# Edge MLP, summing by node and ten propagation steps on a graph

A Trainium2 kernel in raw Bass, and a series of changes to it. Each change is traced through the code, then its result is given.

The kernel walks 196 batches of 512 edges: SP loads indices and destination windows, GpSimd gathers table rows, the tensor engine runs a three-layer MLP with one-hot matmuls, and the scalar engine evacuates PSUM. The Vector engine builds the one-hots and adds each batch's sums into `sT` and its edge counts into `C`, while source counts build up in the PSUM tile `DEG`. If a flag shows that a batch spans too many nodes, a slower general path ordered mainly by one semaphore, `turns`, replaces the fast one. Afterwards the count matrix is copied block by block into `stage`, transposed through PSUM and written back into `C` for the propagation steps. Semaphores order everything between the engines, and small buffers alternate by batch or block.

## The inputs

The reference program's inputs, by name, type and shape:

~~~text
x: float32 [3125, 32]
src: int32 [100000]
dst: int32 [100000]
edge_attr_4: float32 [100000, 4]
L0_gnn_W1: float32 [64, 64]
L0_gnn_b1: float32 [64]
L0_gnn_W2: float32 [64, 128]
L0_gnn_b2: float32 [128]
L0_gnn_W3: float32 [128, 64]
L0_gnn_b3: float32 [64]
L0_gnn_W4: float32 [64, 32]
L0_gnn_b4: float32 [32]
~~~

## The kernel

This version passes the check below. Parts that the changes do not touch are left out, as marked.

~~~python
import numpy as np
import concourse.bass as bass
from concourse import mybir
from contextlib import ExitStack
F32 = mybir.dt.float32
BF16 = mybir.dt.bfloat16
F16 = mybir.dt.float16
I32 = mybir.dt.int32
I16 = mybir.dt.int16
ALU = mybir.AluOpType
ACT = mybir.ActivationFunctionType
AX = mybir.AxisListType
NODES, EDGES, FEAT, HID, HID2 = 3125, 100000, 32, 64, 128
P = 128
BLOCKS = -(-NODES // P)
LASTN = NODES - (BLOCKS - 1) * P
HI = BLOCKS
TILES = 4
BATCH = TILES * P
BATCHES = -(-EDGES // BATCH)
TAIL = EDGES - (BATCHES - 1) * BATCH
GB = BATCHES - P
SPAN = 64
PSPAN = 20
PWIN, PARTS = 32, 3
PCOLS = PSPAN * HI
SLOTS = 4
PROWS = PARTS * PWIN
PAD_DST = 4095
CCOLS = -(-(NODES + PSPAN) * HI // 2) * 2
SCOLS = BLOCKS * P
ITERS, ALPHA, BETA = 10, 0.1, 0.9
GAMMA = float(np.float32(BETA ** ITERS + ALPHA * sum(BETA ** i for i in range(ITERS))))
EPS = 1e-5
CHUNK = 512
CHUNKS = -(-NODES // CHUNK)
SCANS = 4
SCAN = -(-NODES * BLOCKS // ((ITERS - 2) * SCANS) // 2) * 2
assert SCAN * (ITERS - 2) * SCANS <= CCOLS
def build(nc, x, src, dst, W1, b1, W2, b2, W3, b3, W4, b4, out):
    V, A, T, G = nc.vector, nc.scalar, nc.tensor, nc.gpsimd
    ctx = ExitStack()
    with ctx:
        def sb(name, shape, dt):
            return ctx.enter_context(nc.sbuf_tensor(name, shape, dt))
        def sem(name):
            return ctx.enter_context(nc.semaphore(name))
        def dram(name, shape, dt):
            return nc.dram_tensor(name, shape, dt, kind="Internal").ap()
        TABC = 8
# ... lines 51 to 59 left out
        C = sb("C", [P, CCOLS], BF16)
# ... lines 61 to 82 left out
            def __init__(self, ap):
                self.ap, self.at = ap, 0
            def take(self, n):
                self.at += n
                assert self.at <= self.ap.shape[1], (self.at, self.ap.shape)
                return self.ap[:, self.at - n:self.at]
# ... lines 89 to 119 left out
        TMPF = r.at
# ... lines 121 to 126 left out
        TAILF = SCOLS + 9 * 1024
# ... lines 128 to 130 left out
        def batches(dt):
            return r.take(2 * BATCH).bitcast(dt).rearrange("p (c e) -> p c e", c=2)
# ... lines 133 to 151 left out
        bmx = r.take(2)
        pfl = r.take(4)
        tabN = r.take(2 * TABC).bitcast(I32).rearrange("p (c k) -> p c k", c=2)
        psum = ctx.enter_context(nc.psum_tensor("psum", [P, 8, 512], F32))
        banks = [psum[:, n, :] for n in range(8)]
        H1, H2, H3, CP = banks[0:2], banks[2], banks[3], banks[6:8]
        SEG, DEG = psum[:, 4, 0:SPAN], psum[:, 5, 0:HI]
        key_f = key[:, :, :].rearrange("p g j -> p (g j)")
        deg, droot, dinv, c1, cf = (key_f[:, n * BLOCKS:(n + 1) * BLOCKS] for n in range(5))
        s_edges, s_x, s_w, s_pads, s_const = (sem(n) for n in ("s_edges", "s_x", "s_w", "s_pads", "s_const"))
        s_dve = sem("s_dve")
        s_var, s_std = sem("s_var"), sem("s_std")
        s_h, s_wpq, s_h3one = sem("s_h"), sem("s_wpq"), sem("s_h3one")
# ... lines 165 to 179 left out
        h1_done, h1_out = sem("h1_done"), sem("h1_out")
        h2_done, h2_out, h3_done, h3_out = sem("h2_done"), sem("h2_out"), sem("h3_done"), sem("h3_out")
        seg_done, seg_added = sem("seg_done"), sem("seg_added")
        s_gen, flag_set, turns, edges_done = sem("s_gen"), sem("flag_set"), sem("turns"), sem("edges_done")
        scanned, s_max, s_max2, flag2_set, turns2 = sem("scanned"), sem("s_max"), sem("s_max2"), sem("flag2_set"), sem("turns2")
        s_x1pad, s_x1, s_res, s_out, s_out2 = sem("s_x1pad"), sem("s_x1"), sem("s_res"), sem("s_out"), sem("s_out2")
        staged, turned, turn_a, turn_d = sem("staged"), sem("turned"), sem("turn_a"), sem("turn_d")
        m_done, m_read, ones_set = sem("m_done"), sem("m_read"), sem("ones_set")
        v2, sd2, dmx, sdd = sem("v2"), sem("sd2"), sem("dmx"), sem("sdd")
        y_set, o_done, o_out, r_done, y_made = sem("y_set"), sem("o_done"), sem("o_out"), sem("r_done"), sem("y_made")
        y_step, gathers_begun = sem("y_step"), sem("gathers_begun")
        y2_step, landed_gen = sem("y2_step"), sem("landed_gen")
        landed_y = [sem(f"landed_y{k}") for k in range(3)]
        NP, NW, NC = (-(-NODES // n) for n in (PWIN, SPAN, PSPAN))
        LOADS = 3 * 16
        PSTEP, SSTEP, CSTEP = 16 + 3, 4, 4
        P_AT = LOADS + 2
        MLP_AT = P_AT + NP * PSTEP
        S_AT = MLP_AT + 6
        K_AT = S_AT + NW * SSTEP
        C_AT = K_AT + 8
        TURNS = C_AT + NC * CSTEP
        GCOL = 13
        Y_LOADS = 2 * 16
        YT_AT = Y_LOADS + 4
        YTURNS = YT_AT + 2 * TILES
        PASS = 16 + 1 + BATCHES * YTURNS + 1
        def general(e, body_fast, body_general):
            e.wait_ge(flag_set, 1)
            wide_batches = e.value_load(flags[0:1, 0:1], min_val=0, max_val=1)
            with e.If(wide_batches < 1):
                body_fast()
            with e.Else():
                body_general()
        SPLIT = [(0, 5), (5, 10), (10, 18), (18, HI)]
        TD = 2 * 5
        psum_b = psum[:, :, :].bitcast(BF16)
        bankb = [b[:, :].bitcast(BF16) for b in banks]
        MB = 15
        def later(i, n):
            return not (isinstance(i, int) and i < n)
        def turned_cols(w, lo, n):
            return C[:, bass.ds(w * NODES + lo, n)]
        FILLS = [("hT", n) for n in range(7)] + [("src", c) for c in range(2)] + [("pq", n) for n in range(7)] + \
                [(a, c) for a in ("rel", "lo", "hi", "key", "dcol") for c in range(2)]
        PQ_DONE = FILLS.index(("pq", 6)) + 1
        SRC_DONE = FILLS.index(("src", 1)) + 1
        PRE = len(FILLS)
        NAT = {"src": srcf, "lo": floF, "hi": fhi, "key": keyF, "rel": relF, "dcol": dclF}
        def groups(n):
            return range(4 * n, min(4 * n + 4, BLOCKS))
        def part(n, k):
            return pq[:, :, 4 * n:4 * n + len(groups(n)), k, :]
        def by_half(buf, k):
            return buf.rearrange("p (b h f) -> p h b f", h=2, f=HID)[:, :, 0:k, :]
        block = ctx.enter_context(nc.Block())
        @block.sync
        def _(sp):
# ... lines 238 to 248 left out
            sp.dma_start(dst_d[P:BATCHES, :], dN[0:GB, 1, :]).then_inc(s_gen, 16)
            sp.wait_ge(s_keyN, 1)
            sp.dma_start(rel_d[0:P, :], relN[:, 0, :]).then_inc(s_rel, 16)
            sp.dma_start(rel_d[P:BATCHES, :], relN[0:GB, 1, :]).then_inc(s_rel, 16)
            sp.dma_start(tab_d[0:P, :], tabN[:, 0, :]).then_inc(s_tabw, 16)
            sp.dma_start(tab_d[P:BATCHES, :], tabN[0:GB, 1, :]).then_inc(s_tabw, 16)
            sp.wait_ge(s_evac, SRC_DONE)
            sp.dma_start(idx_d, idxt[:, :, :].rearrange("p g j -> p (g j)")).then_inc(s_tables, 16)
            sp.wait_ge(s_tabw, 32)
            sp.dma_start(tab[:, :], tab_d.rearrange("g c -> (g c)").rearrange("(o n) -> o n", o=1)).then_inc(s_tab, 16)
            sp.wait_ge(s_pq1, 7)
            sp.wait_ge(s_pq2, 7)
            for h, table in ((1, q_tab), (0, p_tab)):
                sp.dma_start(table.rearrange("(b p) c -> p b c", p=P), pq[:, h, :, :, :].rearrange("p b k f -> p b (k f)")).then_inc(s_tables, 16)
            sp.wait_ge(s_evac, PRE)
            sp.dma_start(dcol_d, dcolt[:, :, :].rearrange("p g j -> p (g j)")).then_inc(s_dcol, 16)
            sp.wait_ge(s_tab, 16)
            sp.wait_ge(s_rel, 32)
            sp.wait_ge(s_tables, 16 * 3)
            def load(i, s, q, gathered):
                if gathered is not None:
                    sp.wait_ge(landed[q], gathered)
                sp.dma_start(idx[:, q, :], idx_d[:, bass.ds(TILES * i, TILES)]).then_inc(idx_loaded[q], 16)
                base = [sp.value_load(tab[0:1, bass.ds(TABC * i + 4 + u, 1)], min_val=0, max_val=NODES - 1) for u in range(2)]
                if later(i, 2):
                    sp.wait_ge(ohT_made, i - 1)
                sp.dma_start(relb[:, s, :], rel_d[bass.ds(i, 1), :].rearrange("o e -> (o e)").partition_broadcast(PROWS)).then_inc(rel_loaded[s], 16)
                if later(i, 2):
                    sp.wait_ge(h1_done, i - 1)
                for u in range(2):
                    sp.dma_start(pw[:, s, u, :], p_tab[bass.ds(base[u], PWIN), :].rearrange("r (k f) -> k r f", k=PARTS)).then_inc(pw_loaded[s], 16)
            def edges():
                for i in range(SLOTS):
                    load(i, i % 2, i, None)
                with sp.Fori(1, BATCHES // SLOTS) as m:
                    for q in range(SLOTS):
                        load(SLOTS * m + q, q % 2, q, 64 * m)
            def edges_general():
                sp.wait_ge(s_gen, 32)
                sp.wait_ge(s_dcol, 16)
                with sp.Fori(0, BATCHES) as i:
                    at = i * TURNS + 1
                    sp.wait_ge(turns, at)
                    sp.dma_start(idx[:, 0, :], idx_d[:, bass.ds(TILES * i, TILES)]).then_inc(turns, 16)
                    sp.wait_ge(turns, at + 16)
                    sp.dma_start(gidx[:, 1, :], dcol_d[:, bass.ds(TILES * i, TILES)]).then_inc(turns, 16)
                    sp.wait_ge(turns, at + 32)
                    sp.dma_start(grow, dst_d[bass.ds(i, 1), :].rearrange("o e -> (o e)").partition_broadcast(PROWS)).then_inc(turns, 16)
                    with sp.Fori(0, NP) as w:
                        sp.wait_ge(turns, at + P_AT + w * PSTEP)
                        sp.dma_start(pw[:, 0, 0, :], p_tab[bass.ds(w * PWIN, PWIN), :].rearrange("r (k f) -> k r f", k=PARTS)).then_inc(turns, 16)
            general(sp, edges, edges_general)
            sp.wait_ge(s_x1pad, 1)
            sp.dma_start(x1[:, 0:BLOCKS - 1, :], xv).then_inc(s_x1, 16)
            sp.dma_start(x1[0:LASTN, BLOCKS - 1, :], x[(BLOCKS - 1) * P:NODES, :]).then_inc(s_x1, 16)
            sp.wait_ge(s_max, 1)
            sp.dma_start(max_d.rearrange("(n o) -> n o", o=1), roff[:, 0:1]).then_inc(s_max2, 16)
# ... lines 306 to 332 left out
        def _(g):
            G.iota(iota_c[:, :], [[1, PCOLS]], base=0, channel_multiplier=0, allow_small_or_imprecise_dtypes=True).then_inc(s_const, 1)
            G.iota(iota_l[:, :], [[1, P]], base=0, channel_multiplier=0, allow_small_or_imprecise_dtypes=True).then_inc(s_const, 1)
            G.iota(iota_s[:, :], [[1, SPAN]], base=0, channel_multiplier=0, allow_small_or_imprecise_dtypes=True).then_inc(s_const, 1)
            G.iota(pcol[:, :], [[1, 1]], base=0, channel_multiplier=1, allow_small_or_imprecise_dtypes=True).then_inc(s_const, 1)
            for k in range(PARTS):
                g.wait_ge(s_const, 4 + k)
                G.iota(pmod[k * PWIN:(k + 1) * PWIN, :], [[1, 1]], base=0, channel_multiplier=1, allow_small_or_imprecise_dtypes=True).then_inc(s_const, 1)
            g.wait_ge(s_const, 7)
            G.memset(ident[:, :], 0.0).then_inc(s_const, 1)
# ... lines 343 to 347 left out
            G.memset(C[:, 0:T0].bitcast(F32), 0.0).then_inc(s_clear0, 1)
            g.wait_ge(s_evac, 7)
            G.memset(sT[0:HID + 1, :], 0.0).then_inc(s_clear, 1)
            g.wait_ge(s_evac, PQ_DONE)
            G.memset(C[:, T0:T0 + 2 * SCOLS].bitcast(F32), 0.0).then_inc(s_clear, 1)
            g.wait_ge(s_tables, 16 * 3)
            def gather(i, q, loads):
                g.wait_ge(idx_loaded[q], loads)
                if later(i, SLOTS):
                    g.wait_ge(h1_done, i - SLOTS + 1)
                g.sem_inc(gathers_begun, 1)
                for j in range(TILES):
                    G.indirect_dma_start(out=gat[:, q, j, :, :].rearrange("p k f -> p (k f)"), out_offset=None, in_=q_tab,
                                         in_offset=bass.IndirectOffsetOnAxis(ap=idx[:, q, j:j + 1], axis=0)).then_inc(landed[q], 16)
            def edges():
                for i in range(SLOTS):
                    gather(i, i, 16)
                with g.Fori(1, BATCHES // SLOTS) as m:
                    for q in range(SLOTS):
                        gather(SLOTS * m + q, q, 16 * m + 16)
            def edges_general():
                with g.Fori(0, BATCHES) as i:
                    g.wait_ge(turns, i * TURNS + 1 + 48)
                    g.sem_inc(gathers_begun, 1)
                    for j in range(TILES):
                        G.indirect_dma_start(out=gat[:, 0, j, :, :].rearrange("p k f -> p (k f)"), out_offset=None, in_=q_tab,
                                             in_offset=bass.IndirectOffsetOnAxis(ap=idx[:, 0, j:j + 1], axis=0)).then_inc(landed_gen, 16)
            general(g, edges, edges_general)
            g.wait_ge(flag2_set, 1)
            large = g.value_load(flags[0:1, 1:2], min_val=0, max_val=1)
            with g.If(large > 0):
                def gather_y(t, k):
                    with g.Fori(0, BATCHES) as i:
                        g.wait_ge(turns2, t * PASS + 17 + i * YTURNS + 1 + 32)
                        g.sem_inc(gathers_begun, 1)
                        for j in range(TILES):
                            G.indirect_dma_start(out=ygat[:, j * FEAT:(j + 1) * FEAT], out_offset=None, in_=y_tab,
                                                 in_offset=bass.IndirectOffsetOnAxis(ap=gidx[:, 1, j:j + 1], axis=0)).then_inc(landed_y[k], 16)
                gather_y(0, 0)
                with g.Fori(0, (ITERS - 1) // 3) as m:
# ... lines 388 to 404 left out
            def second_part(n):
                k = len(groups(n))
                act.wait_ge(s_pqr, n + 1)
                A.activation(part(n, 1), by_half(pqr[:, n % 2, :], k), ACT.Copy).then_inc(s_pq1, 1)
# ... lines 409 to 426 left out
            def stage1(i, s):
                act.wait_ge(h1_done, i + 1)
                if later(i, 1):
                    act.wait_ge(h2_done, i)
                A.activation(h1s, H1[s][0:HID, :], ACT.Relu).then_inc(h1_out, 1)
            def stage2(i):
                act.wait_ge(h2_done, i + 1)
                if later(i, 1):
                    act.wait_ge(h3_done, i)
                A.activation(h2s, H2, ACT.Relu, bias=b2c[:, 0:1]).then_inc(h2_out, 1)
            def stage3(i):
                act.wait_ge(h3_done, i + 1)
                if later(i, 1):
                    act.wait_ge(seg_done, i)
                A.activation(h3s[:, :, 0:HID], H3[:, 0:TILES * HID].rearrange("p (j f) -> p j f", f=HID), ACT.Relu).then_inc(h3_out, 1)
            def counts_out(i, u):
                act.wait_ge(cp_done[u], i + 1)
                if later(i, 1):
                    act.wait_ge(cp_added[u], i)
                A.activation(cst[:, u, :], CP[u][:, 0:PCOLS], ACT.Copy).then_inc(cst_made[u], 1)
            def step(i, s):
                stage1(i, s)
                if later(i, 1):
                    stage3(i - 1)
                counts_out(i, 0)
                stage2(i)
                counts_out(i, 1)
            def edges():
                step(0, 0)
                step(1, 1)
                with act.Fori(1, BATCHES // 2) as m:
                    step(2 * m, 0)
                    step(2 * m + 1, 1)
                stage3(BATCHES - 1)
            def edges_general():
                with act.Fori(0, BATCHES) as i:
                    at = i * TURNS + 1 + MLP_AT
                    act.wait_ge(turns, at)
                    A.activation(h1s, H1[0][0:HID, :], ACT.Relu).then_inc(turns, 1)
                    act.wait_ge(turns, at + 2)
                    A.activation(h2s, H2, ACT.Relu, bias=b2c[:, 0:1]).then_inc(turns, 1)
                    act.wait_ge(turns, at + 4)
                    A.activation(h3s[:, :, 0:HID], H3[:, 0:TILES * HID].rearrange("p (j f) -> p j f", f=HID), ACT.Relu).then_inc(turns, 1)
# ... lines 470 to 475 left out
            def turn_out(w, s, k):
                act.wait_ge(turned, w + 1)
                for f in (2, 3):
                    lo, hi = SPLIT[f][0] * P, min(SPLIT[f][1] * P, NODES)
                    ins = A.activation(turned_cols(w, lo, hi - lo)[0:k, :], bankb[4 * s + f][0:k, 0:hi - lo], ACT.Copy)
                ins.then_inc(turn_a, 1)
# ... lines 482 to 489 left out
            def chunk_out(t, n, par):
                q = CHUNKS * t + n
                w = min(CHUNK, NODES - n * CHUNK)
                act.wait_ge(o_done, q + 1)
                if not isinstance(t, int) or q >= 2:
                    act.wait_ge(r_done, q - 1)
                A.activation(osb[par][:, 0:w], banks[par][0:3 * FEAT, 0:w], ACT.Copy).then_inc(o_out, 1)
# ... lines 497 to 511 left out
        def _(dve):
            chain = [0]
            def link(ins):
                chain[0] += 1
                ins.then_inc(s_dve, 1)
                dve.wait_ge(s_dve, chain[0])
            def wide(ap):
                return ap.unsqueeze(2).to_broadcast([P, ap.shape[1], FEAT])
            def center(xin, xc, sq):
                link(V.tensor_reduce(stats[:, 0, :], xin, AX.X, ALU.add))
                link(V.tensor_scalar(stats[:, 1, :], stats[:, 0, :], 1.0 / FEAT, None, ALU.mult))
                link(V.tensor_tensor(xc, xin, wide(stats[:, 1, :]), ALU.subtract))
                link(V.tensor_tensor(sq, xc, xc, ALU.mult))
                link(V.tensor_reduce(stats[:, 0, :], sq, AX.X, ALU.add))
            V.memset(x_sb[:, BLOCKS - 1, :], 0.0).then_inc(s_pads, 1)
            V.memset(dN[:, 1, :], PAD_DST).then_inc(s_pads, 1)
            V.memset(sN[:, 1, :], SCOLS - 1).then_inc(s_pads, 1)
            V.memset(ones1[:, :], 1.0).then_inc(s_h3one, 1)
            V.memset(hT[FEAT:FEAT + 1, :], 1.0).then_inc(s_h3one, 1)
            V.memset(wpq[FEAT:FEAT + 1, HID:2 * HID], 0.0).then_inc(s_h3one, 1)
            V.memset(w4s[:, FEAT:FEAT + 1], 0.0).then_inc(s_h3one, 1)
            V.memset(b3f, 0.0).then_inc(s_b3, 1)
            V.memset(ones3[:, :], 1.0).then_inc(s_h3one, 1)
# ... lines 535 to 537 left out
            center(x_sb, xc, sq)
            V.tensor_scalar(stats[:, 1, :], stats[:, 0, :], 1.0 / FEAT, EPS, ALU.mult, ALU.add).then_inc(s_var, 1)
            dve.wait_ge(s_w, 16 * 12)
            V.tensor_tensor(wpq[0:FEAT, 0:HID], wpq[0:FEAT, 0:HID], w1b[:, :], ALU.subtract).then_inc(s_wpq, 1)
# ... lines 542 to 545 left out
            dve.wait_ge(s_edges, 96)
            V.tensor_copy(srcf[:, :, :], sN).then_inc(s_idxN, 1)
            d4 = dN.rearrange("p c (u e) -> p (c u) e", u=2)
            link(V.tensor_reduce(pmn[:, :], d4, AX.X, ALU.min))
# ... lines 550 to 562 left out
            link(V.tensor_scalar(pfl[:, :], pmx[:, :], float(PSPAN), None, ALU.is_ge))
            link(V.tensor_scalar(bmx[:, :], bmx[:, :], float(SPAN), None, ALU.is_ge))
            fl = pfl[:, :].rearrange("p (c u) -> p c u", u=2)
            link(V.memset(tabN[:, :, :], 0))
            link(V.tensor_tensor(bmx[:, :], bmx[:, :], fl[:, :, 0], ALU.max))
            link(V.tensor_tensor(tabN[:, :, 3], bmx[:, :], fl[:, :, 1], ALU.max))
            link(V.tensor_copy(tabN[:, :, 0], bmn[:, :]))
            link(V.tensor_copy(tabN[:, :, 4:6], pn))
            V.tensor_scalar(tabN[:, :, 1:3], pn, float(HI), None, ALU.mult).then_inc(s_keyN, 1)
            def third_part(n):
                k = len(groups(n))
                dve.wait_ge(s_pq1, n + 1)
                V.tensor_tensor(part(n, 2), by_half(pqr[:, n % 2, :], k), part(n, 1), ALU.subtract).then_inc(s_pq2, 1)
            for n in range(7):
                k = len(groups(n))
# ... lines 578 to 585 left out
            dve.wait_ge(s_tab, 16)
            V.tensor_reduce(flags[:, 0:1], tab[:, :].rearrange("o (g c) -> o g c", c=TABC)[:, :, 3], AX.X, ALU.max).then_inc(flag_set, 1)
            for c in range(2):
                link(V.tensor_scalar(relF[:, c, :], dN[:, c, :], bmn[:, c:c + 1], None, ALU.subtract))
# ... lines 590 to 611 left out
            V.memset(h3s[:, :, HID:HID + 1], 1.0).then_inc(s_h3one, 1)
            def onehots_p(i, s, loads):
                dve.wait_ge(rel_loaded[s], loads)
                if later(i, 2):
                    dve.wait_ge(h1_done, i - 1)
                V.tensor_scalar(ohT[:, s, :], relb[:, s, :], pmod[0:PROWS, 0:1], None, ALU.is_equal).then_inc(ohT_made, 1)
            def onehots_s(i, s):
                if later(i, 2):
                    dve.wait_ge(seg_done, i - 1)
                V.tensor_tensor(ohS[:, s, :, :], iota_s[:, :].unsqueeze(1).to_broadcast([P, TILES, SPAN]),
                                relcol[:, bass.ds(i, 1), :].rearrange("p o j -> p (o j)").unsqueeze(2).to_broadcast([P, TILES, SPAN]),
                                ALU.is_equal).then_inc(ohS_made, 1)
            def onehots_lo(i, s):
                if later(i, 2):
                    dve.wait_ge(cp_done[1], i - 1)
                V.tensor_tensor(ohL[:, s, :, :], iota_l[:, :].unsqueeze(1).to_broadcast([P, TILES, P]),
                                locol[:, bass.ds(i, 1), :].rearrange("p o j -> p (o j)").unsqueeze(2).to_broadcast([P, TILES, P]),
                                ALU.is_equal)
                V.tensor_tensor(ohH[:, s, :, :], iota_l[:, 0:HI].unsqueeze(1).to_broadcast([P, TILES, HI]),
                                hicol[:, bass.ds(i, 1), :].rearrange("p o j -> p (o j)").unsqueeze(2).to_broadcast([P, TILES, HI]),
                                ALU.is_equal)
            def onehots_c(i, s):
                kcol = key[:, bass.ds(i, 1), :].rearrange("p o j -> p (o j)")
                for j in range(TILES):
                    ins = V.tensor_scalar(ohC[:, s, j, :], iota_c[:, :], kcol[:, j:j + 1], None, ALU.is_equal)
                    if j % 2:
                        ins.then_inc(ohC_made[j // 2], 1)
            def value(i, col, top):
                return dve.value_load(tab[0:1, bass.ds(TABC * i + col, 1)], min_val=0, max_val=top)
            def add_count(i, u, base):
                dve.wait_ge(cst_made[u], i + 1)
                if later(i, 1) or u:
                    dve.wait_ge(cp_added[1 - u], i + u)
                w = C[:, bass.ds(base, PCOLS)]
                V.tensor_tensor(w, cst[:, u, :], w, ALU.add).then_inc(cp_added[u], 1)
            def add_sums(i, base):
                dve.wait_ge(seg_done, i + 1)
                if later(i, 1):
                    dve.wait_ge(seg_added, i)
                w = sT[0:HID + 1, bass.ds(base, SPAN)]
                V.tensor_tensor(w, SEG[0:HID + 1, :], w, ALU.add).then_inc(seg_added, 1)
            def cleared():
                dve.wait_ge(s_clear, 4)
                dve.wait_ge(s_clear0, 1)
            def step(i, s, loads):
                ahead = loads is not None
                base = [value(i - 1, 1 + u, (NODES - 1) * HI) for u in range(2)] if later(i, 1) else None
                sums = value(i - 2, 0, NODES - 1) if later(i, 2) else None
                if ahead:
                    onehots_p(i + 1, 1 - s, loads)
                if sums is not None:
                    add_sums(i - 2, sums)
                if base:
                    add_count(i - 1, 0, base[0])
                if ahead:
                    onehots_lo(i + 1, 1 - s)
                if base:
                    add_count(i - 1, 1, base[1])
                if ahead:
                    onehots_c(i + 1, 1 - s)
                if ahead:
                    onehots_s(i + 1, 1 - s)
            def edges():
                onehots_p(0, 0, 16)
                onehots_lo(0, 0)
                onehots_c(0, 0)
                onehots_s(0, 0)
                cleared()
                for i in range(3):
                    step(i, i % 2, 16 * ((i + 1) // 2 + 1))
                with dve.Fori(1, BATCHES // 2 - 1) as m:
                    step(2 * m + 1, 1, 16 * m + 32)
                    step(2 * m + 2, 0, 16 * m + 32)
                step(BATCHES - 1, 1, None)
                base = [value(BATCHES - 1, 1 + u, (NODES - 1) * HI) for u in range(2)]
                for u in range(2):
                    add_count(BATCHES - 1, u, base[u])
                for b in (BATCHES - 2, BATCHES - 1):
                    add_sums(b, value(b, 0, NODES - 1))
                dve.wait_ge(cp_added[1], BATCHES)
                dve.wait_ge(seg_added, BATCHES)
            def edges_general():
                cleared()
                wcol = ohS[0:PROWS, 1, 0, 0:1]
                with dve.Fori(0, BATCHES) as i:
                    at = i * TURNS + 1
                    dve.wait_ge(turns, at + LOADS + 1)
                    V.tensor_copy(wcol, pmod[0:PROWS, 0:1]).then_inc(turns, 1)
                    with dve.Fori(0, NP) as w:
                        dve.wait_ge(turns, at + P_AT + w * PSTEP + 16)
                        V.tensor_scalar(ohT[:, 0, :], grow, wcol, None, ALU.is_equal).then_inc(turns, 1)
                        dve.wait_ge(turns, at + P_AT + w * PSTEP + 18)
                        V.tensor_scalar(wcol, wcol, float(PWIN), None, ALU.add).then_inc(turns, 1)
                    dve.wait_ge(turns, at + MLP_AT + 5)
                    V.memset(roff[:, :], 0.0).then_inc(turns, 1)
                    tcol = gidx[:, 1, :].unsqueeze(2).to_broadcast([P, TILES, SPAN])
                    with dve.Fori(0, NW) as w:
                        dve.wait_ge(turns, at + S_AT + w * SSTEP)
                        V.scalar_tensor_tensor(out=ohS[:, 0, :, :], in0=iota_s[:, :].unsqueeze(1).to_broadcast([P, TILES, SPAN]),
                                               scalar=roff[:, 0:1], in1=tcol, op0=ALU.add, op1=ALU.is_equal).then_inc(turns, 1)
                        dve.wait_ge(turns, at + S_AT + w * SSTEP + 2)
                        v = sT[0:HID + 1, bass.ds(w * SPAN, SPAN)]
                        V.tensor_tensor(v, SEG[0:HID + 1, :], v, ALU.add).then_inc(turns, 1)
                        dve.wait_ge(turns, at + S_AT + w * SSTEP + 3)
                        V.tensor_scalar(roff[:, :], roff[:, :], float(SPAN), None, ALU.add).then_inc(turns, 1)
                    dve.wait_ge(turns, at + K_AT)
                    V.tensor_scalar(gidx[:, 2, :], idx[:, 0, :], 7, None, ALU.arith_shift_right).then_inc(turns, 1)
                    dve.wait_ge(turns, at + K_AT + 1)
                    V.tensor_scalar(gidx[:, 3, :], idx[:, 0, :], P - 1, None, ALU.bitwise_and).then_inc(turns, 1)
                    dve.wait_ge(turns, at + K_AT + 2)
                    gkey = gidx[:, 4, :].bitcast(F32)
                    V.tensor_scalar(gkey, gidx[:, 1, :], float(HI), None, ALU.mult).then_inc(turns, 1)
                    dve.wait_ge(turns, at + K_AT + 3)
                    V.tensor_tensor(gkey, gkey, gidx[:, 2, :], ALU.add).then_inc(turns, 1)
                    dve.wait_ge(turns, at + K_AT + 4)
                    V.tensor_tensor(ohL[:, 0, :, :], iota_l[:, :].unsqueeze(1).to_broadcast([P, TILES, P]),
                                    gidx[:, 3, :].unsqueeze(2).to_broadcast([P, TILES, P]), ALU.is_equal).then_inc(turns, 1)
                    dve.wait_ge(turns, at + K_AT + 5)
                    V.tensor_tensor(ohH[:, 0, :, :], iota_l[:, 0:HI].unsqueeze(1).to_broadcast([P, TILES, HI]),
                                    gidx[:, 2, :].unsqueeze(2).to_broadcast([P, TILES, HI]), ALU.is_equal).then_inc(turns, 1)
                    dve.wait_ge(turns, at + K_AT + 7)
                    V.memset(roff[:, :], 0.0).then_inc(turns, 1)
                    with dve.Fori(0, NC) as w:
                        dve.wait_ge(turns, at + C_AT + w * CSTEP)
                        for j in range(TILES):
                            last = V.tensor_scalar(ohC[:, 0, j, :], iota_c[:, :], roff[:, 0:1], gkey[:, j:j + 1], ALU.add, ALU.is_equal)
                        last.then_inc(turns, 1)
                        dve.wait_ge(turns, at + C_AT + w * CSTEP + 2)
                        v = C[:, bass.ds(w * PCOLS, PCOLS)]
                        V.tensor_tensor(v, CP[0][:, 0:PCOLS], v, ALU.add).then_inc(turns, 1)
                        dve.wait_ge(turns, at + C_AT + w * CSTEP + 3)
                        V.tensor_scalar(roff[:, :], roff[:, :], float(PCOLS), None, ALU.add).then_inc(turns, 1)
                dve.wait_ge(turns, BATCHES * TURNS + 1)
            dve.sem_inc(turns, 1)
            general(dve, edges, edges_general)
            dve.sem_inc(edges_done, 1)
            V.memset(x1[:, BLOCKS - 1, :], 0.0).then_inc(s_x1pad, 1)
            def copy_block(w, s, k):
                if later(w, 2):
                    dve.wait_ge(turned, w - 1)
                V.tensor_copy(stage[s][:, 0:k * HI], C[:, bass.ds(w * (P * HI), k * HI)]).then_inc(staged, 1)
            def turn_out(w, s, k):
                dve.wait_ge(turned, w + 1)
                V.tensor_copy(turned_cols(w, 0, TD * P)[0:k, :].rearrange("p (f n) -> p f n", f=2),
                              psum_b[0:k, 4 * s:4 * s + 2, 0:TD * P // 2]).then_inc(turn_d, 1)
            V.tensor_scalar(deg, DEG, 1.0, None, ALU.max).then_inc(dmx, 1)
            copy_block(0, 0, P)
            copy_block(1, 1, P)
            dve.wait_ge(m_done, 1)
            dve.wait_ge(s_x1, 32)
# ... lines 762 to 773 left out
            center(x1, ah, tmpf)
            V.tensor_scalar(stats[:, 1, :], stats[:, 0, :], 1.0 / FEAT, EPS, ALU.mult, ALU.add).then_inc(v2, 1)
            turn_out(0, 0, P)
            copy_block(2, 0, P)
# ... lines 778 to 789 left out
            def split(y, res, dest):
                link(V.tensor_copy(dest[:, :, 0, :], y))
                link(V.tensor_tensor(res, y, dest[:, :, 0, :], ALU.subtract))
                link(V.tensor_copy(dest[:, :, 1, :], res))
                return V.tensor_tensor(dest[:, :, 2, :], res, dest[:, :, 1, :], ALU.subtract)
# ... lines 795 to 822 left out
                def step(ins):
                    done[0] += 1
                    ins.then_inc(y_step, 1)
                    dve.wait_ge(y_step, (5 * q if not last else 5 * CHUNKS * t + n) + done[0])
# ... lines 827 to 912 left out
        def _(pe):
# ... lines 914 to 937 left out
            def rows_q(bank, q, start):
                for j in range(TILES):
                    for k in range(PARTS):
                        last = T.matmul(bank[0:HID, j * P:(j + 1) * P], gat[:, q, j, k, :], identb[:, :],
                                        start=start and j == 0 and k == 0, stop=not start, skip_group_check=True)
                return last
            def stage1(i, s, q, loads, lands):
                pe.wait_ge(pw_loaded[s], loads)
                pe.wait_ge(ohT_made, i + 1)
                if later(i, 2):
                    pe.wait_ge(h1_out, i - 1)
                for u in range(2):
                    h = slice(u * 256, u * 256 + 256)
                    T.matmul(H1[s][0:HID, h], pw[:, s, u, :], ohT[:, s, h], start=u == 0, stop=False, skip_group_check=True)
                pe.wait_ge(landed[q], lands)
                rows_q(H1[s], q, False).then_inc(h1_done, 1)
            def third_layer():
                T.matmul(H3[:, 0:TILES * HID], ones3[:, :], b3p[:, :, :].rearrange("o j f -> o (j f)"), start=True, stop=False, skip_group_check=True)
                for j in range(TILES):
                    last = T.matmul(H3[:, j * HID:(j + 1) * HID], h2s[:, j * P:(j + 1) * P], w3s[:, :], start=False, stop=True, skip_group_check=True)
                return last
            def stage2(i):
                pe.wait_ge(h1_out, i + 1)
                if later(i, 1):
                    pe.wait_ge(h2_out, i)
                T.matmul(H2, w2s[:, :], h1s, start=True, stop=True).then_inc(h2_done, 1)
            def stage3(i):
                pe.wait_ge(h2_out, i + 1)
                if later(i, 1):
                    pe.wait_ge(h3_out, i)
                third_layer().then_inc(h3_done, 1)
            def node_sums(i, s):
                pe.wait_ge(h3_out, i + 1)
                pe.wait_ge(ohS_made, i + 1)
                if later(i, 1):
                    pe.wait_ge(seg_added, i)
                for j in range(TILES):
                    last = T.matmul(SEG[0:HID + 1, :], h3s[:, j, :], ohS[:, s, j, :], start=j == 0, stop=j == TILES - 1)
                last.then_inc(seg_done, 1)
            def counts(i, s, u):
                pe.wait_ge(ohC_made[u], i + 1)
                if later(i, 1):
                    pe.wait_ge(cst_made[u], i)
                for j in (2 * u, 2 * u + 1):
                    T.matmul(DEG, ohL[:, s, j, :], ohH[:, s, j, :], start=False, stop=False, skip_group_check=True)
                    last = T.matmul(CP[u][:, 0:PCOLS], ohL[:, s, j, :], ohC[:, s, j, :], start=j == 2 * u, stop=j == 2 * u + 1)
                last.then_inc(cp_done[u], 1)
            def step(i, s, q, loads, lands):
                stage1(i, s, q, loads, lands)
                if later(i, 1):
                    stage3(i - 1)
                counts(i, s, 0)
                stage2(i)
                if later(i, 1):
                    node_sums(i - 1, 1 - s)
                counts(i, s, 1)
            def edges():
                pe.wait_ge(s_b3p, 1)
                for i in range(SLOTS):
                    step(i, i % 2, i, 32 * (i // 2) + 32, 64)
                with pe.Fori(1, BATCHES // SLOTS) as m:
                    for q in range(SLOTS):
                        step(SLOTS * m + q, q % 2, q, 64 * m + 32 * (q // 2) + 32, 64 * m + 64)
                stage3(BATCHES - 1)
                node_sums(BATCHES - 1, 1)
            def edges_general():
                pe.wait_ge(s_b3p, 1)
                with pe.Fori(0, BATCHES) as i:
                    at = i * TURNS + 1
                    pe.wait_ge(turns, at + LOADS)
                    pe.wait_ge(landed_gen, 64 * i + 64)
                    rows_q(H1[0], 0, True).then_inc(turns, 1)
                    with pe.Fori(0, NP) as w:
                        pe.wait_ge(turns, at + P_AT + w * PSTEP + 17)
                        T.matmul(H1[0][0:HID, :], pw[:, 0, 0, :], ohT[:, 0, :], start=False, stop=False, skip_group_check=True).then_inc(turns, 1)
                    pe.wait_ge(turns, at + MLP_AT + 1)
                    T.matmul(H2, w2s[:, :], h1s, start=True, stop=True).then_inc(turns, 1)
                    pe.wait_ge(turns, at + MLP_AT + 3)
                    third_layer().then_inc(turns, 1)
                    with pe.Fori(0, NW) as w:
                        pe.wait_ge(turns, at + S_AT + w * SSTEP + 1)
                        for j in range(TILES):
                            last = T.matmul(SEG[0:HID + 1, :], h3s[:, j, :], ohS[:, 0, j, :], start=j == 0, stop=j == TILES - 1)
                        last.then_inc(turns, 1)
                    pe.wait_ge(turns, at + K_AT + 6)
                    for j in range(TILES):
                        last = T.matmul(DEG, ohL[:, 0, j, :], ohH[:, 0, j, :], start=False, stop=False, skip_group_check=True)
                    last.then_inc(turns, 1)
                    with pe.Fori(0, NC) as w:
                        pe.wait_ge(turns, at + C_AT + w * CSTEP + 1)
                        for j in range(TILES):
                            last = T.matmul(CP[0][:, 0:PCOLS], ohL[:, 0, j, :], ohC[:, 0, j, :], start=j == 0, stop=j == TILES - 1)
                        last.then_inc(turns, 1)
            pe.wait_ge(s_clear0, 1)
            T.matmul(DEG, identb[:, :], C[:, 0:HI], start=True, stop=False, skip_group_check=True)
            general(pe, edges, edges_general)
            pe.wait_ge(edges_done, 1)
            for b in range(BLOCKS):
                bank, k = (banks[6], b) if b < MB else (banks[7], b - MB)
                last = T.matmul(bank[:, k * (FEAT + 1):(k + 1) * (FEAT + 1)], sT[0:HID + 1, b * P:(b + 1) * P], w4s[:, :], start=True, stop=True)
            last.then_inc(m_done, 1)
            def turn(w, s, k):
                pe.wait_ge(staged, w + 1)
                if later(w, 2):
                    pe.wait_ge(turn_a, w - 1)
                    pe.wait_ge(turn_d, w - 1)
                v = stage[s].rearrange("p (t a) -> p t a", a=HI)
                for f, (lo, hi) in enumerate(SPLIT):
                    for a in range(lo, hi):
                        last = T.transpose(bankb[4 * s + f][0:k, (a - lo) * P:(a - lo + 1) * P], v[:, 0:k, a], identb[:, :])
                last.then_inc(turned, 1)
            pe.wait_ge(dmx, 1)
            turn(0, 0, P)
# ... lines 1051 to 1058 left out
            def gather_groups(t, n, par):
                q = CHUNKS * t + n
                pe.wait_ge(o_out, q + 1)
                if later(t, 1) or q >= 2:
                    pe.wait_ge(y_made, q - 1)
                for b in range(4 * n, min(4 * n + 4, BLOCKS)):
                    k = P if b < BLOCKS - 1 else LASTN
                    o = b - 4 * n
                    last = T.matmul(banks[2 + par][0:k, o * FEAT:(o + 1) * FEAT], osb[par][:, o * P:o * P + k], sum3[0:3 * FEAT, :],
                                    start=True, stop=True)
                last.then_inc(r_done, 1)
# ... lines 1070 to 1112 left out
_INS = ["x", "src", "dst"] + [f"L0_gnn_{a}{n}" for n in range(1, 5) for a in "Wb"]
def kernel(**inputs):
# ... lines 1115 to 1118 left out
    for name in _INS:
        a = np.ascontiguousarray(inputs[name])
        arrays[f"in_{name}"] = a
        args.append(nc.dram_tensor(f"in_{name}", a.shape, mybir.dt.from_np(a.dtype), kind="ExternalInput").ap())
    result = nc.dram_tensor("out_0", (NODES, FEAT), F32, kind="ExternalOutput").ap()
# ... lines 1124 to 1126 left out
~~~

## The check

Each version is built for the chip and then run in the instruction-level simulator with its race detector on. The run must end, and the outputs must be finite and agree with the reference within bounds. A version can fail by a data race (a PSUM bank conflict among them), a semaphore race, a deadlock, NaN or inf, wrong values, a read of memory that it has not written, or a refusal by the build. The simulator fills memory that was never written with NaN and refuses most reads of bytes that still belong to an earlier tile.

## Change 1, to the kernel above

~~~diff
--- before.py
+++ after.py
@@ -351,20 +351,18 @@
             g.wait_ge(s_evac, PQ_DONE)
             G.memset(C[:, T0:T0 + 2 * SCOLS].bitcast(F32), 0.0).then_inc(s_clear, 1)
             g.wait_ge(s_tables, 16 * 3)
-            def gather(i, q, loads):
+            def gather(q, loads):
                 g.wait_ge(idx_loaded[q], loads)
-                if later(i, SLOTS):
-                    g.wait_ge(h1_done, i - SLOTS + 1)
                 g.sem_inc(gathers_begun, 1)
                 for j in range(TILES):
                     G.indirect_dma_start(out=gat[:, q, j, :, :].rearrange("p k f -> p (k f)"), out_offset=None, in_=q_tab,
                                          in_offset=bass.IndirectOffsetOnAxis(ap=idx[:, q, j:j + 1], axis=0)).then_inc(landed[q], 16)
             def edges():
                 for i in range(SLOTS):
-                    gather(i, i, 16)
+                    gather(i, 16)
                 with g.Fori(1, BATCHES // SLOTS) as m:
                     for q in range(SLOTS):
-                        gather(SLOTS * m + q, q, 16 * m + 16)
+                        gather(q, 16 * m + 16)
             def edges_general():
                 with g.Fori(0, BATCHES) as i:
                     g.wait_ge(turns, i * TURNS + 1 + 48)
~~~

`gather` on the GpSimd queue loses its batch argument and its wait on `h1_done`, keeping only the wait on `idx_loaded[q]`. Two things are to be checked: whether `idx_loaded[q]` reaching its count implies that the `rows_q` matmuls reading the slot's previous `gat[:, q]` have finished, and whether each count passed as `loads` stands for the index load of that same batch.

SP runs `load` batch by batch. From i = 2 on, `load` of batch i waits for `h1_done` at i - 1 before its `pw` loads, and only then does SP reach the next batch's index load. So the index load of batch i is issued after `h1_done` reached i - 2, which covers batches 0 to i - 3. The slot's previous user is batch i - 4. `h1_done` rises on the last matmul of `rows_q`, and the Trainium skill's TensorE page states that matmuls complete in program order. For batch 4 the wait seen was 2 and slot 0 needs 1. `idx_loaded[q]` at its count therefore proves `gat[:, q]` free.

In this path only that index load adds to `idx_loaded[q]`, 16 per batch. Batch 4m + q is load m + 1 of its slot, and `16 * m + 16` is passed, or 16 for the first four. SP waits for `landed[q]` at 64m before reloading, and those gathers had waited for the previous count, so two loads never fill one count together. Each count stands for its own batch's indices.

Verdict: it passes the check.

Result: the version passed the check.

## Change 2, to the kernel above

~~~diff
--- before.py
+++ after.py
@@ -183,6 +183,7 @@
         s_gen, flag_set, turns, edges_done = sem("s_gen"), sem("flag_set"), sem("turns"), sem("edges_done")
         scanned, s_max, s_max2, flag2_set, turns2 = sem("scanned"), sem("s_max"), sem("s_max2"), sem("flag2_set"), sem("turns2")
         s_x1pad, s_x1, s_res, s_out, s_out2 = sem("s_x1pad"), sem("s_x1"), sem("s_res"), sem("s_out"), sem("s_out2")
+        staged_g = sem("staged_g")
         staged, turned, turn_a, turn_d = sem("staged"), sem("turned"), sem("turn_a"), sem("turn_d")
         m_done, m_read, ones_set = sem("m_done"), sem("m_read"), sem("ones_set")
         v2, sd2, dmx, sdd = sem("v2"), sem("sd2"), sem("dmx"), sem("sdd")
@@ -213,6 +214,7 @@
                 body_general()
         SPLIT = [(0, 5), (5, 10), (10, 18), (18, HI)]
         TD = 2 * 5
+        STAGE_G = 44
         psum_b = psum[:, :, :].bitcast(BF16)
         bankb = [b[:, :].bitcast(BF16) for b in banks]
         MB = 15
@@ -373,6 +375,17 @@
                         G.indirect_dma_start(out=gat[:, 0, j, :, :].rearrange("p k f -> p (k f)"), out_offset=None, in_=q_tab,
                                              in_offset=bass.IndirectOffsetOnAxis(ap=idx[:, 0, j:j + 1], axis=0)).then_inc(landed_gen, 16)
             general(g, edges, edges_general)
+            g.wait_ge(edges_done, 1)
+            def copy_block(w, s):
+                if later(w, 2):
+                    g.wait_ge(turned, w - 1)
+                G.tensor_copy(stage[s][:, 0:STAGE_G * HI], C[:, bass.ds(w * (P * HI), STAGE_G * HI)]).then_inc(staged_g, 1)
+            copy_block(0, 0)
+            copy_block(1, 1)
+            with g.Fori(1, BLOCKS // 2) as m:
+                for s in range(2):
+                    copy_block(2 * m + s, s)
+            copy_block(BLOCKS - 1, 0)
             g.wait_ge(flag2_set, 1)
             large = g.value_load(flags[0:1, 1:2], min_val=0, max_val=1)
             with g.If(large > 0):
@@ -749,9 +762,10 @@
             def copy_block(w, s, k):
                 if later(w, 2):
                     dve.wait_ge(turned, w - 1)
-                V.tensor_copy(stage[s][:, 0:k * HI], C[:, bass.ds(w * (P * HI), k * HI)]).then_inc(staged, 1)
+                V.tensor_copy(stage[s][:, STAGE_G * HI:k * HI], C[:, bass.ds(w * (P * HI) + STAGE_G * HI, (k - STAGE_G) * HI)]).then_inc(staged, 1)
             def turn_out(w, s, k):
                 dve.wait_ge(turned, w + 1)
+                dve.wait_ge(staged_g, w + 1)
                 V.tensor_copy(turned_cols(w, 0, TD * P)[0:k, :].rearrange("p (f n) -> p f n", f=2),
                               psum_b[0:k, 4 * s:4 * s + 2, 0:TD * P // 2]).then_inc(turn_d, 1)
             V.tensor_scalar(deg, DEG, 1.0, None, ALU.max).then_inc(dmx, 1)
@@ -1038,6 +1052,7 @@
             last.then_inc(m_done, 1)
             def turn(w, s, k):
                 pe.wait_ge(staged, w + 1)
+                pe.wait_ge(staged_g, w + 1)
                 if later(w, 2):
                     pe.wait_ge(turn_a, w - 1)
                     pe.wait_ge(turn_d, w - 1)
~~~

The first `STAGE_G * HI` columns of each block's copy into `stage[s]` move from the Vector engine to GpSimd, which signals `staged_g`. Two things are to be checked: whether both parts of `stage[s]` are complete before `turn` reads them and free before either `copy_block` rewrites them, and whether GpSimd has read its columns of `C` before either `turn_out` overwrites them.

GpSimd writes columns 0 to 1100 of `stage[s]` and signals `staged_g`; Vector writes from 1100 to `k * HI`, which is 3200, or 1325 for the last block. Both queues are strict FIFO, as the Trainium skill's PSUM page states, so a count of w + 1 means block w's part is in. `turn` waits for both counts. GpSimd's calls cover blocks 0, 1, 2 to 23 and 24. From w = 2 either copy waits for `turned` at w - 1, which covers block w - 2, the previous reader of that buffer. Both parts are complete when read and free when rewritten, and copy w needs no turn later than w - 2, so no circle forms.

`turn_out` of block w fills `C` columns 3125w to 3125w + 3125, Vector the first 1280 and Scalar the rest. Block w + 1 is copied from column 3200(w + 1), beyond that range, so only copies of blocks up to w overlap it. Both engines wait for `turned` at w + 1, which the tensor engine raises only after `staged_g` at w + 1. GpSimd's reads are finished by then.

Verdict: it passes the check.

Result: the version passed the check.

## Change 3, on top of change 2

~~~diff
--- before.py
+++ after.py
@@ -155,7 +155,7 @@
         psum = ctx.enter_context(nc.psum_tensor("psum", [P, 8, 512], F32))
         banks = [psum[:, n, :] for n in range(8)]
         H1, H2, H3, CP = banks[0:2], banks[2], banks[3], banks[6:8]
-        SEG, DEG = psum[:, 4, 0:SPAN], psum[:, 5, 0:HI]
+        SEG, DEG = [psum[:, 4, 0:SPAN], psum[:, 4, SPAN:2 * SPAN]], psum[:, 5, 0:HI]
         key_f = key[:, :, :].rearrange("p g j -> p (g j)")
         deg, droot, dinv, c1, cf = (key_f[:, n * BLOCKS:(n + 1) * BLOCKS] for n in range(5))
         s_edges, s_x, s_w, s_pads, s_const = (sem(n) for n in ("s_edges", "s_x", "s_w", "s_pads", "s_const"))
@@ -538,7 +538,7 @@
                 link(V.tensor_reduce(stats[:, 0, :], sq, AX.X, ALU.add))
             V.memset(x_sb[:, BLOCKS - 1, :], 0.0).then_inc(s_pads, 1)
             V.memset(dN[:, 1, :], PAD_DST).then_inc(s_pads, 1)
-            V.memset(sN[:, 1, :], SCOLS - 1).then_inc(s_pads, 1)
+            V.memset(sN[:, 1, :], 0).then_inc(s_pads, 1)
             V.memset(ones1[:, :], 1.0).then_inc(s_h3one, 1)
             V.memset(hT[FEAT:FEAT + 1, :], 1.0).then_inc(s_h3one, 1)
             V.memset(wpq[FEAT:FEAT + 1, HID:2 * HID], 0.0).then_inc(s_h3one, 1)
@@ -657,12 +657,12 @@
                     dve.wait_ge(cp_added[1 - u], i + u)
                 w = C[:, bass.ds(base, PCOLS)]
                 V.tensor_tensor(w, cst[:, u, :], w, ALU.add).then_inc(cp_added[u], 1)
-            def add_sums(i, base):
+            def add_sums(i, s, base):
                 dve.wait_ge(seg_done, i + 1)
                 if later(i, 1):
                     dve.wait_ge(seg_added, i)
                 w = sT[0:HID + 1, bass.ds(base, SPAN)]
-                V.tensor_tensor(w, SEG[0:HID + 1, :], w, ALU.add).then_inc(seg_added, 1)
+                V.tensor_tensor(w, SEG[s][0:HID + 1, 0:SPAN], w, ALU.add).then_inc(seg_added, 1)
             def cleared():
                 dve.wait_ge(s_clear, 4)
                 dve.wait_ge(s_clear0, 1)
@@ -672,8 +672,6 @@
                 sums = value(i - 2, 0, NODES - 1) if later(i, 2) else None
                 if ahead:
                     onehots_p(i + 1, 1 - s, loads)
-                if sums is not None:
-                    add_sums(i - 2, sums)
                 if base:
                     add_count(i - 1, 0, base[0])
                 if ahead:
@@ -682,6 +680,8 @@
                     add_count(i - 1, 1, base[1])
                 if ahead:
                     onehots_c(i + 1, 1 - s)
+                if sums is not None:
+                    add_sums(i - 2, s, sums)
                 if ahead:
                     onehots_s(i + 1, 1 - s)
             def edges():
@@ -700,7 +700,7 @@
                 for u in range(2):
                     add_count(BATCHES - 1, u, base[u])
                 for b in (BATCHES - 2, BATCHES - 1):
-                    add_sums(b, value(b, 0, NODES - 1))
+                    add_sums(b, b % 2, value(b, 0, NODES - 1))
                 dve.wait_ge(cp_added[1], BATCHES)
                 dve.wait_ge(seg_added, BATCHES)
             def edges_general():
@@ -724,7 +724,7 @@
                                                scalar=roff[:, 0:1], in1=tcol, op0=ALU.add, op1=ALU.is_equal).then_inc(turns, 1)
                         dve.wait_ge(turns, at + S_AT + w * SSTEP + 2)
                         v = sT[0:HID + 1, bass.ds(w * SPAN, SPAN)]
-                        V.tensor_tensor(v, SEG[0:HID + 1, :], v, ALU.add).then_inc(turns, 1)
+                        V.tensor_tensor(v, SEG[0][0:HID + 1, 0:SPAN], v, ALU.add).then_inc(turns, 1)
                         dve.wait_ge(turns, at + S_AT + w * SSTEP + 3)
                         V.tensor_scalar(roff[:, :], roff[:, :], float(SPAN), None, ALU.add).then_inc(turns, 1)
                     dve.wait_ge(turns, at + K_AT)
@@ -983,10 +983,10 @@
             def node_sums(i, s):
                 pe.wait_ge(h3_out, i + 1)
                 pe.wait_ge(ohS_made, i + 1)
-                if later(i, 1):
-                    pe.wait_ge(seg_added, i)
+                if later(i, 2):
+                    pe.wait_ge(seg_added, i - 1)
                 for j in range(TILES):
-                    last = T.matmul(SEG[0:HID + 1, :], h3s[:, j, :], ohS[:, s, j, :], start=j == 0, stop=j == TILES - 1)
+                    last = T.matmul(SEG[s][0:HID + 1, 0:SPAN], h3s[:, j, :], ohS[:, s, j, :], start=j == 0, stop=j == TILES - 1)
                 last.then_inc(seg_done, 1)
             def counts(i, s, u):
                 pe.wait_ge(ohC_made[u], i + 1)
@@ -1031,7 +1031,7 @@
                     with pe.Fori(0, NW) as w:
                         pe.wait_ge(turns, at + S_AT + w * SSTEP + 1)
                         for j in range(TILES):
-                            last = T.matmul(SEG[0:HID + 1, :], h3s[:, j, :], ohS[:, 0, j, :], start=j == 0, stop=j == TILES - 1)
+                            last = T.matmul(SEG[0][0:HID + 1, 0:SPAN], h3s[:, j, :], ohS[:, 0, j, :], start=j == 0, stop=j == TILES - 1)
                         last.then_inc(turns, 1)
                     pe.wait_ge(turns, at + K_AT + 6)
                     for j in range(TILES):
~~~

`SEG` becomes two 64-column halves, both in PSUM bank 4, used by alternate batches, `add_sums` moves later in `step`, and padding in `sN` becomes 0. Two things are to be checked: whether padded edges with source 0 leave node 0's count in `DEG` correct, and whether `add_sums` reads one half of `SEG` intact and safely while `node_sums` may start on the other.

The 196 batches hold 100352 edges, so 352 are padding. `counts` adds `ohL` by `ohH` into `DEG`, and both come from the source alone. Source 0 is partition 0, column 0, so node 0 gains 352, where 3199 fell past node 3124. This is a real fault, but it shows only when outputs are compared after the run.

`SEG[0]` and `SEG[1]` are columns 0:64 and 64:128 of `psum[:, 4]`: one 2048-byte bank, partitions 0 to 64. A start on one half clears bits, not data, so the other half's finished sum survives. Vector reads batch 0's half late in its `step` for i = 2. `node_sums` of batch 1 skips `seg_added`, because `later(i, 2)` is false; `ohS_made` at 2 dates from step 0, and the tensor engine's other waits reach Vector only through step 1.

So it can write bank 4 while `add_sums` reads it. The Trainium skill's PSUM page says two engines on one bank and quadrant collide even at disjoint columns. This race arises inside the edge loop, before any output exists.

Verdict: it fails with a data race.

Result: the version failed with a data race.

~~~text
PsumBankConflict: PSUM bank conflict (core 0): PE WRITE(psum) and the earlier DVE READ(psum) both use PSUM bank 4, partitions 0-31, and nothing orders them: the earlier instruction is DVE instruction #110 and engine PE is only synchronized with DVE instructions through #97. Two engines may not access one 2048-byte PSUM bank within the same 32-partition quadrant at the same time, reads included and whether or not their bytes overlap (here partitions 0-64 on DVE and 0-64 on PE): the bank is one single-ported RAM per partition and the hardware does not arbitrate. On trn2 the NEFF runs to completion and NRT reports TRAINIUM_NC_ERROR_TYPE_PSUM_COLLISION (NRT_EXEC_COMPLETED_WITH_ERR, code 1004), a colliding read can return corrupted data and a colliding Activation or DVE write is mostly dropped; measured for every pairing of a PE write, an Activation read or write and a DVE read or write in one block, clean across quadrants and across banks. Order the two with a semaphore wait, or put them on different banks. (neuron-cc's scheduler fences such pairs, in a pass concourse does not run; Tile serializes the accesses to each PSUM bank.)
[cut]
~~~

## Change 4, on top of change 2

~~~diff
--- before.py
+++ after.py
@@ -538,7 +538,7 @@
                 link(V.tensor_reduce(stats[:, 0, :], sq, AX.X, ALU.add))
             V.memset(x_sb[:, BLOCKS - 1, :], 0.0).then_inc(s_pads, 1)
             V.memset(dN[:, 1, :], PAD_DST).then_inc(s_pads, 1)
-            V.memset(sN[:, 1, :], SCOLS - 1).then_inc(s_pads, 1)
+            V.memset(sN[:, 1, :], 0).then_inc(s_pads, 1)
             V.memset(ones1[:, :], 1.0).then_inc(s_h3one, 1)
             V.memset(hT[FEAT:FEAT + 1, :], 1.0).then_inc(s_h3one, 1)
             V.memset(wpq[FEAT:FEAT + 1, HID:2 * HID], 0.0).then_inc(s_h3one, 1)
@@ -1052,7 +1052,6 @@
             last.then_inc(m_done, 1)
             def turn(w, s, k):
                 pe.wait_ge(staged, w + 1)
-                pe.wait_ge(staged_g, w + 1)
                 if later(w, 2):
                     pe.wait_ge(turn_a, w - 1)
                     pe.wait_ge(turn_d, w - 1)
~~~

The tensor engine's `turn` no longer waits on `staged_g`, and the padding source index in `sN` changes from `SCOLS - 1` to 0. Two things are to be checked: whether the remaining waits in `turn` order GpSimd's part of `stage[s]` before the transposes that read it, and whether padded edges with source 0 leave node 0's count in `DEG` correct.

GpSimd writes columns 0 to 1100 of `stage[s]` and signals `staged_g`; Vector writes the rest and signals `staged`. Before `turn(0, 0, P)` the tensor engine waits for `edges_done`, `dmx` and `staged` at 1. The last two are raised by Vector instructions, and `edges_done` is what GpSimd itself waits on, so it stands ahead of the copy. At w = 0 the `turn_a` and `turn_d` waits are skipped; later, `turn_d` at w - 1 reaches only `staged_g` at w - 1, which is block w - 2.

The transposes read `v[:, 0:k, a]` for t from 0 to 127, and t below 44 lies in GpSimd's columns. Nothing orders GpSimd's copy of block 0 before the first of them, so `stage[0]` is read while it may still be being written: a data race.

The second place is faulty too. The 352 padded edges, 100352 less 100000, reach `DEG` through `ohL` and `ohH`, which know only the source, so source 0 adds 352 to node 0's count. That shows only in the outputs, and the race is met earlier, at the first transposes.

Verdict: it fails with a data race.

Result: the version failed with a data race.

~~~text
RaceCondition: Single-core race (core 0)
READ(work) without proper synchronization with prior op WRITE(work) which is Pool instruction #804, but this READ is only synchronized with Pool instructions through #19.
Prior Instruction I-791 :  PL TensorCopy wait:S[edges_done]>=1 out=[dt.bfloat16@work_set:[[15200, 128], [1, 1100]]] in=[dt.bfloat16@C_set:[[78626, 128], [1, 1100]]]  update:S[staged_g]++1
Current Instruction I-3971 :  PE Matmult wait:S[staged]>=1 out=[dt.bfloat16@psum_set:[[8192, 128], [1, 128]]] in=[dt.bfloat16@identb_set:[[128, 128], [1, 128]], dt.bfloat16@work_set:[[15200, 128], [25, 128]]] start_tensor_calc=True stop_tensor_calc=True is_transpose=True tile_size=(128, 128) tile_position=(0, 0) 
~~~

## Change 5, on top of change 2

~~~diff
--- before.py
+++ after.py
@@ -538,7 +538,7 @@
                 link(V.tensor_reduce(stats[:, 0, :], sq, AX.X, ALU.add))
             V.memset(x_sb[:, BLOCKS - 1, :], 0.0).then_inc(s_pads, 1)
             V.memset(dN[:, 1, :], PAD_DST).then_inc(s_pads, 1)
-            V.memset(sN[:, 1, :], SCOLS - 1).then_inc(s_pads, 1)
+            V.memset(sN[:, 1, :], 0).then_inc(s_pads, 1)
             V.memset(ones1[:, :], 1.0).then_inc(s_h3one, 1)
             V.memset(hT[FEAT:FEAT + 1, :], 1.0).then_inc(s_h3one, 1)
             V.memset(wpq[FEAT:FEAT + 1, HID:2 * HID], 0.0).then_inc(s_h3one, 1)
~~~

The fill value of `sN[:, 1, :]`, which remains as the source index of padded edges, changes from `SCOLS - 1` to 0. Two things are to be checked: whether padded edges with source 0 leave node 0's count in `DEG` correct, and whether their destination `PAD_DST` keeps them out of the counts added to `C` and the sums added to `sT`.

The 196 batches of 512 hold 100352 edges, so 352 are padding. `counts` multiplies `ohL` by `ohH` into `DEG`, one-hots of the source's low seven bits and of the source shifted right by seven. No destination enters that product. In the version it starts from, source 3199 landed at partition 127, column 24, past node 3124. Source 0 lands at partition 0, column 0, which is node 0. `DEG` there ends 352 above its true count, and `deg` takes it with only a floor of 1. Edges average 32 per node, so if node 0 is near that average its degree becomes about twelve times too large.

The destination is 4095. `relF` subtracts the batch minimum, at most 3124, leaving at least 971, while `ohS` matches 0 to 63: `sT` gains nothing. A window of `C` spans 500 columns, 20 destinations, from a base that the load bounds by `(NODES - 1) * HI`, and the general windows end at 78500 against a key of at least 79975. `C` and `sT` stay clean. The degree of a real node does not, so the outputs that depend on it are wrong.

Verdict: it gives wrong values.

Result: the version gave wrong values.

~~~text
output 0 (3125, 32): relative error 3.404e-02 (under 2e-2 is asked for); farthest at (0, 15): 1.05303156375885 for 1.3650202751159668
~~~
